# A change to a kernel

A Trainium2 kernel in raw Bass. Each change is traced through the code before it is run; then its result is given, and at the end why.

## The inputs

From the reference program:

~~~python
kernel_name = 'mk_gnn_preln_d2_gnn_r8_a18b32'
~~~

The reference program's inputs, by name, type and shape:

~~~text
x: float32 [6250, 64]
src: int32 [200000]
dst: int32 [200000]
edge_attr_16: float32 [200000, 16]
L0_gnn_msg_w: float32 [3, 144, 64]
L0_gnn_msg_b: float32 [3, 64]
L0_gnn_upd_w: float32 [3, 128, 64]
L0_gnn_upd_b: float32 [3, 64]
L1_gnn_W1: float32 [64, 128]
L1_gnn_b1: float32 [128]
L1_gnn_W2: float32 [128, 64]
L1_gnn_b2: float32 [64]
L1_gnn_t: float32 [1]
~~~

## The kernel

This version passes the check below. Parts that the changes do not touch are left out, as marked.

~~~python
from contextlib import ExitStack
import concourse.bass as bass
from concourse import mybir
P = 128
N = 6250
D = 64
ED = 16
E = 200000
LAYERS = 3
H1 = 128
NT = -(-N // P)
# ... lines 12 to 19 stand in the diff
ROWS = EP // ROW
KEEP_W = EP // P
GROUPS = [(c, min(4, NT - c)) for c in range(0, NT, 4)]
NG = len(GROUPS)
# ... lines 24 to 27 left out
assert FIRST_COPY + NG <= CLEARS and 3 * NG <= NT
EPS_LN = 1e-5
# ... lines 30 to 37 stand in the diff
ACT = mybir.ActivationFunctionType
AX = mybir.AxisListType
assert START_ROWS * D == P * 64 * ZW and ZW <= 2 * 2 * K * 2 * D
def done(w):
# ... lines 42 to 48 stand in the diff
        def ps(name):
            return [ctx.enter_context(nc.psum_tensor(f"{name}{i}", [P, 512], F32)) for i in range(2)]
        def sem(name):
            return ctx.enter_context(nc.semaphore(name))
        table = nc.dram_tensor("table", (NP, D), F32).ap()
        start_rows = nc.dram_tensor("start_rows", (START_ROWS, D), F32).ap()
# ... lines 55 to 68 stand in the diff
        afill = sb("afill", [P, 2, UE])
# ... lines 70 to 76 stand in the diff
        mb_all = sb("mb_all", [P, 2 * D])
        ub_col = sb("ub_col", [D, 1])
# ... lines 79 to 82 left out
        t_col = sb("t_col", [P, 1])
        ident = sb("ident", [P, P])
# ... lines 85 to 87 left out
        node_f = sb("node_f", [P, NT])
# ... lines 89 to 91 left out
        before = sb("before", [P, NT])
# ... lines 93 to 108 left out
        psN, psB, psV, psS = ps("psN"), ps("psB"), ps("psV"), ps("psS")
# ... lines 110 to 112 left out
        def logit(r):
            return big[:, r * HB + 520:r * HB + 520 + UE]
        def expo(r):
# ... lines 116 to 122 stand in the diff
            return afill[:, g % 2, :]
# ... lines 124 to 132 stand in the diff
        zero_ready = sem("zero_ready")
        cleared = [sem(f"cleared{q}") for q in range(3)]
        consts_ready = sem("consts_ready")
        ids_ready = sem("ids_ready")
        v_step = sem("v_step")
# ... lines 138 to 143 left out
        seam_parts = sem("seam_parts")
        seam_reduced = sem("seam_reduced")
# ... lines 146 to 152 stand in the diff
        table_weights_in = sem("table_weights_in")
        edge_weights_in = sem("edge_weights_in")
# ... lines 155 to 158 left out
        tab_mult = sem("tab_mult")
        ab_ready = sem("ab_ready")
        table_stored = sem("table_stored")
        scattered = sem("scattered")
        seam_got = sem("seam_got")
        seam_stored = sem("seam_stored")
# ... lines 165 to 172 stand in the diff
        b_ready = sem("b_ready")
        filled = sem("filled")
        pre_ready = sem("pre_ready")
        m_ready = sem("m_ready")
        s_ready = sem("s_ready")
        s_turned = sem("s_turned")
        so_ready = sem("so_ready")
        s_stored = [sem(f"s_stored{j}") for j in range(2)]
# ... lines 181 to 191 left out
        msg_ready = sem("msg_ready")
        logit_ready = sem("logit_ready")
# ... lines 194 to 199 left out
        weighted_ready = sem("weighted_ready")
        den_ready = sem("den_ready")
        max_stored = [sem(f"max_stored{j}") for j in range(2)]
# ... lines 203 to 215 left out
        first = [s_stored[0], s_stored[1], max_stored[0]] + [s_stored[0], s_stored[1], max_stored[1]]
        clear_marks = []
# ... lines 218 to 224 stand in the diff
        numden_u = numden.rearrange("(h u p k) f -> h u p (k f)", h=2, p=P, k=K)
        max_u = maxima.rearrange("f (u e) -> u f e", e=UE)
# ... lines 227 to 230 left out
        def by_k(tile, k):
            return tile.rearrange("c (p k) -> c k p", k=K)[:, k, :]
# ... lines 233 to 237 left out
        def _(sp):
# ... lines 239 to 242 left out
            sp.dma_start(big[:, 0:KEEP_W].bitcast(I32), dst.rearrange("(p e) -> p e", p=P)).then_inc(dst_loaded, 16)
            sp.dma_start(big[:, 2048:2048 + KEEP_W].bitcast(I32), dst_before.rearrange("(p e) -> p e", p=P)).then_inc(dst_loaded, 16)
            sp.dma_start(row_wide(pre).bitcast(I32), dst_last.partition_broadcast(P)).then_inc(last_loaded, 16)
            sp.dma_start(res[:, :, :], x_v).then_inc(x_loaded, 16)
            sp.dma_start(w1_sb[:, :], w1).then_inc(mlp_loaded, 16)
            sp.dma_start(w2_sb[:, :], w2).then_inc(mlp_loaded, 16)
            sp.dma_start(b1_col[:, :], b1.rearrange("(p a) -> p a", a=1)).then_inc(mlp_loaded, 16)
            sp.dma_start(b2_all[:, :], b2.partition_broadcast(P)).then_inc(mlp_loaded, 16)
            sp.dma_start(t_col[:, :], t.partition_broadcast(P)).then_inc(mlp_loaded, 16)
# ... lines 252 to 268 stand in the diff
                sp.dma_start(wc[ED:2 * ED, D:2 * D], msg_w[l, 2 * D:2 * D + ED, :]).then_inc(edge_weights_in, 16)
                sp.dma_start(wu[:, :], upd_w[l, :, :]).then_inc(upd_weights_in, 16)
                sp.dma_start(ub_col[:, :], upd_b[bass.ds(l, 1), :].rearrange("a f -> f a")).then_inc(upd_weights_in, 16)
                for g, (c0, n) in enumerate(GROUPS):
                    sp.wait_ge(ab_ready, l * NG + g + 1)
                    sp.dma_start(table_v[:, c0:c0 + n, :], ab[:, c0:c0 + n, D:2 * D]).then_inc(table_stored, 16)
                if not isinstance(l, int):
                    table_weights(l + 1)
# ... lines 277 to 309 stand in the diff
                sp.wait_ge(max_stored[r], 16 * (1 + UNITS // 2))
            column = sp.value_load(seam_i[0:1, 1:2], min_val=0, max_val=HALF - 1)
            last_row = numden[HALF:EP, :][bass.ds(column, 1), :].rearrange("a (q f) -> a q f", q=2)
            sp.dma_start(seam_part0, numden[HALF - 1:HALF, :].rearrange("a (q f) -> a q f", q=2)).then_inc(seam_parts_in, 16)
# ... lines 314 to 325 left out
        def _(pool):
# ... lines 327 to 333 left out
            for c in range(NT):
                if c >= 4:
                    pool.wait_ge(row_counted, c - 3)
                pool.indirect_dma_start(
                    out=G[:, c % 4].rearrange("p k h f -> p (k h f)")[:, 0:ROW].bitcast(I32), out_offset=None, in_=dst_rows,
                    in_offset=bass.IndirectOffsetOnAxis(ap=row_i[:, c:c + 1], axis=0)).then_inc(row_got[c % 4], 16)
            pool.wait_ge(seam_parts, 1)
# ... lines 341 to 355 stand in the diff
                    pool.sem_inc(pool_turn, 1)
                    for c in range(c0, c0 + n):
                        pool.indirect_dma_start(
                            out=start_rows, out_offset=bass.IndirectOffsetOnAxis(ap=start_i[:, c:c + 1], axis=0),
                            in_=ab[:, c, 0:D], in_offset=None).then_inc(scattered, 16)
                pool.wait_ge(scattered, l * (16 * NT) + 16 * NT)
                pool.sem_inc(pool_turn, 1)
                pool.indirect_dma_start(
                    out=seam_row[:, :], out_offset=None, in_=start_rows,
                    in_offset=bass.IndirectOffsetOnAxis(ap=seam_i[:, 0:1], axis=0)).then_inc(seam_got, 16)
# ... lines 366 to 375 stand in the diff
                        pool.indirect_dma_start(
                            out=nodes[:, c, D:2 * D], out_offset=None, in_=sums,
                            in_offset=bass.IndirectOffsetOnAxis(ap=end_i[:, c:c + 1], axis=0)).then_inc(agg_got[g], 16)
            with pool.Fori(0, LAYERS - 1) as l:
                round_edges(l)
# ... lines 381 to 388 stand in the diff
                pool.wait_ge(max_stored[r], 16 * (1 + UNITS // 2))
            pool.wait_ge(seam_patched, 16)
            for g, (c0, n) in enumerate(GROUPS):
                for c in range(c0, c0 + n):
                    pool.indirect_dma_start(
                        out=ab[:, c, :], out_offset=None, in_=numden,
                        in_offset=bass.IndirectOffsetOnAxis(ap=end_i[:, c:c + 1], axis=0)).then_inc(agg_got[g], 16)
        @block.scalar
        def _(act):
# ... lines 398 to 404 left out
            def columns(turned, copied, bank, tile, base, g, used=None):
                n = GROUPS[g][1]
                rows = D if tile is table_columns else P
# ... lines 408 to 411 left out
            def store_slot(w, j):
                act.wait_ge(s_stored[j % 2], (w - j) * 16 + 32 * (j // 2) + 32)
            for q in range(CLEARS):
# ... lines 415 to 419 left out
                    nc.scalar.activation(std[:, :], var[:, :], ACT.Sqrt).then_inc(std_ready, 1)
                if FIRST_COPY <= q < FIRST_COPY + NG:
# ... lines 422 to 432 stand in the diff
                        nc.scalar.activation(rows, psS[r][:, :].rearrange("p (k h f) -> p k h f", k=K, h=2),
# ... lines 434 to 440 stand in the diff
                if g >= 2:
                    act.wait_ge(tab_mult, l * NG + (NG + g - 1))
                nc.scalar.activation(table_columns(g)[0:D, 0:n * P], psB[g % 2][0:D, 0:n * P], ACT.Relu,
                                     bias=ub_col[:, 0:1]).then_inc(tab_copied, 1)
            def keep_rows(l, g):
                c0, n = GROUPS[g]
                act.wait_ge(ab_ready, l * NG + (NG + g + 1))
                for a in range(0, n, 2):
                    b = min(2, n - a)
                    ins = nc.scalar.activation(
# ... lines 451 to 463 left out
            for s in range(NG + 2):
# ... lines 465 to 468 left out
                if s >= 2:
                    c0, n = GROUPS[s - 2]
                    act.wait_ge(var_ready, s)
# ... lines 472 to 491 stand in the diff
                rows = So[:, r, :].rearrange("p (h k q f) -> p q k h f", h=2, k=K, q=2)
                for q, bank in ((0, psS[r]), (1, psV[r])):
                    ins = nc.scalar.activation(rows[:, q], bank[:, :].rearrange("p (k h f) -> p k h f", k=K, h=2), ACT.Copy)
                ins.then_inc(so_ready, 1)
                act.wait_ge(so_ready, done(w))
# ... lines 497 to 504 stand in the diff
                        back(*ahead(i, j))
            front(0, 0)
            turn(0, first=True)
# ... lines 508 to 514 stand in the diff
                columns(fin_turned, fin_copied, psN, update_columns, 0, g, fin_hidden)
                act.wait_ge(fin_hidden, g + 1)
                if g >= 2:
                    act.wait_ge(fin_mult, g - 1)
                nc.scalar.activation(m[:, g % 2, 0:n * P], psB[g % 2][:, 0:n * P], ACT.Relu, bias=b1_col[:, 0:1])\
# ... lines 520 to 526 stand in the diff
                c0, n = GROUPS[g]
                if g >= 2:
                    pe.wait_ge(copied, base + g - 1)
                for c in range(n):
                    ins = pe.transpose(bank[g % 2][:, c * P:(c + 1) * P], nodes[:, c0 + c, :], ident[:, :])
                ins.then_inc(turned, 1)
            def make_table(base, g, last=False):
# ... lines 534 to 541 left out
                for c in range(GROUPS[g][1]):
                    x_t = table_columns(g)[0:D, c * P:(c + 1) * P]
                    if last:
                        ins = pe.matmul(psS[g % 2][:, c * D:(c + 1) * D], x_t, ident[0:D, 0:D], start=True, stop=True)
                    else:
                        ins = pe.matmul(table_bank(g, c)[:, c % 2 * 3 * D:(c % 2 + 1) * 3 * D], x_t, wtab[:, :],
# ... lines 548 to 559 left out
            for s in range(NG + 1):
                if s < NG:
# ... lines 562 to 587 stand in the diff
                            ins = pe.transpose(psS[r][:, k * P:(k + 1) * P], by_k(sT[:, r, :], k), ident[:, :])
                        ins.then_inc(s_turned, 1)
            with pe.Fori(0, LAYERS - 1) as l:
# ... lines 591 to 605 left out
            pe.wait_ge(upd_weights_in, LAYERS * 32)
            for s in range(NG + 2):
                if s < NG:
                    pe.wait_ge(agg_ready, (LAYERS - 1) * NG + s + 1)
                    turn_nodes(upd_turned, upd_copied, psN, (LAYERS - 1) * NG, s)
                if 1 <= s < NG + 1:
                    update(LAYERS - 1, s - 1)
                if s >= 2:
# ... lines 614 to 639 stand in the diff
                turn(i)
            turn(TURNS - 1, last=True)
            pe.wait_ge(mlp_loaded, 80)
            def last_product(g):
# ... lines 644 to 646 left out
                for c in range(GROUPS[g][1]):
                    ins = pe.matmul(psV[g % 2][:, c * D:(c + 1) * D], m[:, g % 2, c * P:(c + 1) * P], w2_sb[:, :],
# ... lines 649 to 664 left out
        def _(dve):
            steps = [0]
            def step(ins):
                steps[0] += 1
                ins.then_inc(v_step, 1)
                dve.wait_ge(v_step, steps[0])
# ... lines 671 to 705 left out
            nc.vector.tensor_copy(wtab[:, 2 * D:3 * D], ident[0:D, 0:D]).then_inc(identity_copied, 1)
            dve.wait_ge(x_loaded, 16)
            layer_norm(1).then_inc(h_ready, 1)
            def copy_table(base, g):
                c0, n = GROUPS[g]
                dve.wait_ge(tab_mult, base + g + 1)
                for a in range(0, n, 2):
                    b = min(2, n - a)
                    ins = nc.vector.tensor_tensor(ab[:, c0 + a:c0 + a + b, :],
# ... lines 715 to 721 stand in the diff
                    dve.wait_ge(row_counted, c - 1)
                nc.vector.scalar_tensor_tensor(
                    out=m[:, c % 2, 0:ROW], in0=G[:, c % 4].rearrange("p k h f -> p (k h f)")[:, 0:ROW].bitcast(I32),
                    scalar=node_f[:, c:c + 1], in1=sT[:, 0, 0:ROW],
                    op0=ALU.is_le, op1=ALU.mult, accum_out=upto[:, c:c + 1]).then_inc(row_counted, 1)
                if c % 3 == 2 and c // 3 < NG:
                    copy_table(0, c // 3)
            dve.wait_ge(row_counted, NT)
# ... lines 730 to 733 left out
            tt, ts = nc.vector.tensor_tensor, nc.vector.tensor_scalar
# ... lines 735 to 752 left out
            step(ts(seam_all[:, 0:1], seam_all[:, 0:1], float(HALF), None, ALU.add))
# ... lines 754 to 780 stand in the diff
                dve.wait_ge(seam_spread, l + 1)
            def take_sums(l, g):
                c0, n = GROUPS[g]
                agg = nodes[:, c0:c0 + n, D:2 * D]
                dve.wait_ge(agg_got[g], l * (16 * n) + 16 * n)
# ... lines 786 to 791 stand in the diff
                for s in range(NG + 2):
                    if s + 1 < NG:
# ... lines 794 to 799 stand in the diff
                rg, lo, hi = res[:, c0:c0 + n, :], nodes[:, c0:c0 + n, 0:D], nodes[:, c0:c0 + n, D:2 * D]
                mg, vg = mean[:, c0:c0 + n], var[:, c0:c0 + n]
                dve.wait_ge(tab_mult, LAYERS * NG + g + 1)
                tt(rg, rg, psS[g % 2][:, 0:n * D].rearrange("p (c f) -> p c f", c=n), ALU.add).then_inc(res_ready, 1)
# ... lines 804 to 810 left out
            def norm_end(g):
# ... lines 812 to 816 left out
                ts(ab[:, c0:c0 + n, 0:D], lo, 0.0, EPS_MSG, ALU.max, ALU.add).then_inc(msg_ready, 1)
                dve.wait_ge(msg_ready, g + 1)
                step(ts(lo, lo, 0.0, None, ALU.max))
            take_sums(LAYERS - 1, 0)
            for s in range(NG + 3):
                if s + 1 < NG:
                    take_sums(LAYERS - 1, s + 1)
                if 2 <= s < NG + 2:
# ... lines 825 to 837 stand in the diff
                dve.wait_ge(pen_ready, done(v))
                nc.vector.tensor_tensor_scan(run_max(r, 1, UE + 1), pre[:, r, :], logit(r), run_max(r, 0, 1),
                                             ALU.add, ALU.max).then_inc(max_ready, 1)
                dve.wait_ge(max_ready, done(v))
                tt(expo(r)[:, 0:UE], run_max(r, 0, UE), run_max(r, 1, UE + 1), ALU.subtract).then_inc(fall_ready, 1)
                tt(expo(r)[:, UE:2 * UE], logit(r), run_max(r, 1, UE + 1), ALU.subtract)
# ... lines 844 to 853 stand in the diff
                dve.wait_ge(weighted_ready, done(v))
                nc.vector.tensor_tensor_scan(sT[:, r, :], expo(r)[:, 0:UE], weighted(r),
# ... lines 856 to 866 stand in the diff
            turn(TURNS - 1, last=True)
# ... lines 868 to 873 left out
            tt(seam_max, seam_max, top.broadcast_to([1, 2, D]), ALU.subtract).then_inc(seam_diff, 1)
# ... lines 875 to 881 left out
            for g, (c0, n) in enumerate(GROUPS):
# ... lines 883 to 888 left out
                if g >= 3:
                    dve.wait_ge(fin_mult, g - 2)
                    tt(res[:, c0 - 12:c0 - 8, :], res[:, c0 - 12:c0 - 8, :],
                       psV[(g - 3) % 2][:, 0:4 * D].rearrange("p (c f) -> p c f", c=4), ALU.add).then_inc(fin_done, 1)
            for g in range(NG - 3, NG):
                c0, n = GROUPS[g]
                dve.wait_ge(fin_mult, g + 1)
                tt(res[:, c0:c0 + n, :], res[:, c0:c0 + n, :],
                   psV[g % 2][:, 0:n * D].rearrange("p (c f) -> p c f", c=n), ALU.add).then_inc(fin_done, 1)
def kernel(**inputs):
    import numpy as np
    import concourse.bacc as bacc
# ... lines 901 to 907 stand in the diff
    attr[:E] = inputs["edge_attr_16"]
    attr = np.ascontiguousarray(attr.reshape(2, HALF, ED).transpose(0, 2, 1)).reshape(2 * ED, HALF)
# ... lines 910 to 916 stand in the diff
        "b2": inputs["L1_gnn_b2"], "t": inputs["L1_gnn_t"],
# ... lines 918 to 925 left out
~~~

## The check

Each version is built for the chip and then run in the instruction-level simulator with its race detector on. The run must end, and the outputs must be finite and agree with the reference within bounds. A version can fail by a data race, a semaphore race, a deadlock, NaN or inf, wrong values, a read of memory that it has not written, or a refusal by the build. The simulator fills memory that was never written with NaN and refuses most reads of bytes that still belong to an earlier tile.

## Change 1, to the kernel above

~~~diff
--- before.py
+++ after.py
@@ -12,8 +12,15 @@
 NP = NT * P
 K = 4
 UE = P * K
-TURNS = -(-E // (2 * UE * 4))
-UNITS = 4 * TURNS
+LAP = 7
+LAPS = 2
+TURN = LAPS * LAP
+TURNS = -(-E // (2 * UE * TURN))
+ALL_LAPS = LAPS * TURNS
+UNITS = TURN * TURNS
+FETCHED = LAP - 1
+SLOTS = LAPS * FETCHED
+PAD = LAP * UE
 HALF = UNITS * UE
 EP = 2 * HALF
 ROW = 256
@@ -30,8 +37,15 @@
 EPS_MSG = 1e-7
 FAR = 1.0e38
 WEIGHTS_CLEAR = 4
-CREDIT = 4
+CREDIT = 16
+OH_SLOTS = 14
+PIECES = 3
+LATE = (10, 10, 10, 10, 9, 0, 0)
+assert UNITS * 2 * UE >= E and LATE[-1] == 0 and sum(LATE) == LAP * LAP == NT
+assert (LAPS * NT) % OH_SLOTS == 0 and CREDIT > OH_SLOTS and CREDIT > TURN
 F32 = mybir.dt.float32
+BF16 = mybir.dt.bfloat16
+I16 = mybir.dt.int16
 I32 = mybir.dt.int32
 U8 = mybir.dt.uint8
 ALU = mybir.AluOpType
@@ -42,7 +56,19 @@
     return w + 1 + CREDIT
 def freed(w, slots):
     return w - slots + 1 + CREDIT
-def build(nc, x, src, dst, dst_before, dst_last, attr, msg_w, msg_b, upd_w, upd_b, w1, b1, w2, b2, t, out):
+def dense(j):
+    return j % LAP == LAP - 1
+def slot(j):
+    return j - j // LAP
+def back_to(j):
+    if dense(j):
+        return LAP
+    return 3 if j % LAP >= 3 else 4
+def oh_at(q, a):
+    return (q * NT + a) % OH_SLOTS
+def late_steps(x):
+    return range(sum(LATE[:x]), sum(LATE[:x + 1]))
+def build(nc, x, src, src_rows, dst, dst_before, dst_last, attr, msg_w, msg_b, upd_w, upd_b, w1, b1, w2, b2, t, out):
     with ExitStack() as ctx:
         def sb(name, shape, dt=F32):
             return ctx.enter_context(nc.sbuf_tensor(name, shape, dt))
@@ -55,14 +81,14 @@
         sums = nc.dram_tensor("sums", (EP, D), F32).ap()
         numden = nc.dram_tensor("numden", (EP, 2 * D), F32).ap()
         maxima = nc.dram_tensor("maxima", (2 * D, HALF), F32).ap()
-        keep_d = nc.dram_tensor("keep_d", (EP,), U8).ap()
+        keep_d = nc.dram_tensor("keep_d", (2, HALF + PAD), U8).ap()
         bounds_d = nc.dram_tensor("bounds_d", (NP + 1,), F32).ap()
-        keep = sb("keep", [P, HALF], U8)
+        keep = sb("keep", [P, LAPS, PAD], U8)
         nodes = sb("nodes", [P, NT, 2 * D])
         big = sb("big", [P, NT * 2 * D])
         ab = big[:, :].rearrange("p (c f) -> p c f", c=NT)
         res = sb("res", [P, NT, D])
-        G = sb("G", [P, 4, K, 2, D])
+        G = sb("G", [P, SLOTS, K, 2, D])
         V = sb("V", [P, 2, K, 2, D])
         At = sb("At", [2 * ED, 2, UE])
         So = sb("So", [P, 2, 2 * K * 2 * D])
@@ -70,7 +96,11 @@
         pre = sb("pre", [P, 2, UE])
         m = sb("m", [P, 2, UE])
         sT = sb("sT", [P, 2, UE])
-        idx = sb("idx", [P, 4, 2 * K], I32)
+        idx = sb("idx", [P, LAPS, FETCHED * 2 * K], I32)
+        near = sb("near", [P, 2 * UE], I32)
+        away = sb("away", [P, LAPS, 2 * UE], I16)
+        oh = sb("oh", [P, OH_SLOTS, 2 * UE], BF16)
+        pieces = sb("pieces", [P, NT, PIECES, D], BF16)
         wtab = sb("wtab", [D, 3 * D])
         wc = sb("wc", [2 * ED, 2 * D])
         wu = sb("wu", [2 * D, D])
@@ -116,7 +146,10 @@
             return big[:, r * HB + 1040:r * HB + 1040 + 2 * UE]
         def weighted(r):
             return big[:, r * HB + 2064:r * HB + 2064 + UE]
-        psM = psB + psN
+        psD, psK = psN
+        psM = psB + [psK]
+        def message_bank(j):
+            return psD if dense(j) else psM[slot(j) % 3]
         def update_columns(g):
             return V[:, g % 2].rearrange("p k h f -> p (k h f)")
         def table_columns(g):
@@ -124,9 +157,9 @@
         def table_bank(g, c):
             return (psS, psV)[c // 2][g % 2]
         def after(i, j):
-            return (i, j + 1) if j < 3 else (i + 1, 0)
+            return (i, j + 1) if j < TURN - 1 else (i + 1, 0)
         def ahead(i, j):
-            return (i, j - 1) if j > 0 else (i - 1, 3)
+            return (i, j - 1) if j > 0 else (i - 1, TURN - 1)
         x_loaded = sem("x_loaded")
         dst_loaded = sem("dst_loaded")
         last_loaded = sem("last_loaded")
@@ -146,7 +179,14 @@
         index_ready = sem("index_ready")
         keep_ready = sem("keep_ready")
         keep_stored = sem("keep_stored")
-        keep_loaded = sem("keep_loaded")
+        keep_padded = sem("keep_padded")
+        keep_loaded = [sem(f"keep_loaded{q}") for q in range(LAPS)]
+        near_loaded = sem("near_loaded")
+        away_ready = sem("away_ready")
+        oh_ready = sem("oh_ready")
+        oh_used = sem("oh_used")
+        residue = sem("residue")
+        pieces_ready = sem("pieces_ready")
         var_ready = sem("var_ready")
         std_ready = sem("std_ready")
         h_ready = sem("h_ready")
@@ -165,8 +205,8 @@
         pool_turn = sem("pool_turn")
         pe_turn = sem("pe_turn")
         dve_turn = sem("dve_turn")
-        idx_ready = [sem(f"idx_ready{j}") for j in range(4)]
-        gathered = [sem(f"gathered{j}") for j in range(4)]
+        idx_ready = [sem(f"idx_ready{q}") for q in range(LAPS)]
+        gathered = [sem(f"gathered{g}") for g in range(SLOTS)]
         attr_ready = [sem(f"attr_ready{j}") for j in range(2)]
         v_ready = [sem(f"v_ready{j}") for j in range(2)]
         v_turned = sem("v_turned")
@@ -218,7 +258,9 @@
         for q in range(CLEARS):
             s = first[q] if q < 6 else cleared[q % 3]
             clear_marks.append((s, 16 * (1 + sum(s is a for a, _ in clear_marks))))
-        src_u = src.rearrange("(u p k) -> u p k", p=P, k=2 * K)
+        src_l = src.rearrange("(l p k) -> l p k", p=P, k=FETCHED * 2 * K)
+        keep_l = keep_d.rearrange("h (l e) -> h l e", e=PAD)
+        rows_l = src_rows.rearrange("(l e) -> l e", e=2 * UE)
         attr_u = attr.rearrange("c (u e) -> u c e", e=UE)
         start_u = start_rows[0:EP, :].rearrange("(h u p k) f -> h u p k f", h=2, p=P, k=K)
         sums_u = sums.rearrange("(h u p k) f -> h u p (k f)", h=2, p=P, k=K)
@@ -252,17 +294,28 @@
             sp.wait_ge(v_step, WEIGHTS_CLEAR)
             table_weights(0)
             sp.wait_ge(keep_ready, 1)
-            sp.dma_start(keep_d.rearrange("(p e) -> p e", p=P), big[:, 4096:4096 + KEEP_W // 4].bitcast(U8)).then_inc(keep_stored, 16)
-            sp.wait_ge(keep_stored, 16)
+            for h in range(2):
+                sp.dma_start(keep_d[h, 0:HALF].rearrange("(p e) -> p e", p=D),
+                             big[D * h:D * h + D, 4096:4096 + KEEP_W // 4].bitcast(U8)).then_inc(keep_stored, 16)
+            sp.wait_ge(keep_stored, 32)
+            for h in range(2):
+                sp.dma_start(keep_d[h, HALF:HALF + PAD].rearrange("(a e) -> a e", a=16),
+                             keep_d[h, 0:PAD].rearrange("(a e) -> a e", a=16)).then_inc(keep_padded, 16)
+            sp.wait_ge(keep_padded, 32)
             sp.wait_ge(v_step, 1)
             sp.dma_start(bounds_d[0:1].rearrange("(a b) -> a b", a=1), zero_col[:, :]).then_inc(bounds_stored, 16)
             sp.wait_ge(upto_ready, 1)
             sp.dma_start(bounds_d[1:NP + 1].rearrange("(p c) -> p c", p=P), upto[:, :]).then_inc(bounds_stored, 16)
             sp.wait_ge(bounds_stored, 32)
             sp.dma_start(before[:, :], bounds_d[0:NP].rearrange("(p c) -> p c", p=P)).then_inc(bounds_loaded, 16)
-            def load_idx(w, i, j):
-                sp.wait_ge(b_ready, freed(w, 4))
-                sp.dma_start(idx[:, j, :], src_u[i * 4 + j]).then_inc(idx_ready[j], 16)
+            def load_idx(n, q):
+                sp.dma_start(idx[:, q, :], src_l[n]).then_inc(idx_ready[q], 16)
+            def load_keep(n, q):
+                for h in range(2):
+                    sp.dma_start(keep[D * h:D * h + D, q, :],
+                                 keep_l[h, n].partition_broadcast(D)).then_inc(keep_loaded[q], 16)
+            def load_near(n):
+                sp.dma_start(near[:, :], rows_l[n].partition_broadcast(P)).then_inc(near_loaded, 16)
             def round_edges(l):
                 sp.wait_ge(tab_mult, l * NG + NG)
                 sp.dma_start(wc[0:ED, 0:D], msg_w[l, 2 * D:2 * D + ED, :]).then_inc(edge_weights_in, 16)
@@ -277,33 +330,46 @@
                 sp.wait_ge(seam_got, l * 16 + 16)
                 sp.dma_start(start_rows[HALF:HALF + 1, :], seam_row[0:1, :]).then_inc(seam_stored, 16)
                 with sp.Fori(0, TURNS) as i:
-                    for j in range(4):
-                        w = (l * TURNS + i) * 4 + j
-                        load_idx(w, i, j)
+                    for j in range(TURN):
+                        w, q = (l * TURNS + i) * TURN + j, j // LAP
+                        if j % LAP == 1:
+                            sp.wait_ge(s_ready, freed(w, 2))
+                            load_keep(i * LAPS + (q + 1), 1 - q)
+                            sp.wait_ge(b_ready, freed(w, 2))
+                            load_idx(i * LAPS + (q + 1), 1 - q)
+                            sp.wait_ge(away_ready, (l * TURNS + i) * LAPS + (q + 1))
+                            load_near(i * LAPS + (q + 1))
                         sp.wait_ge(b_ready, freed(w, 2))
-                        sp.dma_start(At[:, j % 2, :], attr_u[i * 4 + j]).then_inc(attr_ready[j % 2], 16)
+                        sp.dma_start(At[:, j % 2, :], attr_u[i * TURN + j]).then_inc(attr_ready[j % 2], 16)
                         sp.wait_ge(seam_stored, l * 16 + 16)
                         sp.wait_ge(v_turned, freed(w, 2))
                         for h in range(2):
-                            sp.dma_start(V[:, j % 2, :, h, :], start_u[h, i * 4 + j]).then_inc(v_ready[j % 2], 16)
+                            sp.dma_start(V[:, j % 2, :, h, :], start_u[h, i * TURN + j]).then_inc(v_ready[j % 2], 16)
                 for r in range(2):
-                    sp.wait_ge(s_stored[r], l * (64 * TURNS) + (64 * TURNS + 32))
+                    sp.wait_ge(s_stored[r], l * (16 * UNITS) + (16 * UNITS + 32))
                 sp.dma_start(seam_sum[:, :], sums[HALF - 1, :].partition_broadcast(P)).then_inc(seam_loaded, 16)
+            load_idx(0, 0)
+            load_near(0)
+            load_keep(0, 0)
             all_cleared(sp)
-            for h in range(2):
-                for q in range(4):
-                    a, w = q * (HALF // 4), HALF // 4
-                    sp.dma_start(keep[D * h:D * h + D, a:a + w],
-                                 keep_d[h * HALF + a:h * HALF + a + w].partition_broadcast(D)).then_inc(keep_loaded, 16)
             with sp.Fori(0, LAYERS - 1) as l:
                 round_edges(l)
             round_edges(LAYERS - 1)
             for g, (c0, n) in enumerate(GROUPS):
                 sp.wait_ge(msg_ready, g + 1)
                 sp.dma_start(table_v[:, c0:c0 + n, :], ab[:, c0:c0 + n, 0:D]).then_inc(table_stored, 16)
-            with sp.Fori(0, TURNS) as i:
-                for j in range(4):
-                    load_idx((i + LAYERS * TURNS) * 4 + j, i, j)
+            def turn(i, last=False):
+                for q in range(LAPS - 1 if last else LAPS):
+                    v = i * TURN + q * LAP
+                    sp.wait_ge(s_ready, done(v + LAYERS * UNITS))
+                    load_keep(i * LAPS + (q + 1), 1 - q)
+                    sp.wait_ge(b_ready, done(v + LAYERS * UNITS))
+                    load_idx(i * LAPS + (q + 1), 1 - q)
+                    sp.wait_ge(away_ready, (i + LAYERS * TURNS) * LAPS + (q + 1))
+                    load_near(i * LAPS + (q + 1))
+            with sp.Fori(0, TURNS - 1) as i:
+                turn(i)
+            turn(TURNS - 1, last=True)
             W = (LAYERS + 1) * UNITS
             for r in range(2):
                 sp.wait_ge(s_stored[r], 32 * (1 + W // 2))
@@ -341,15 +407,17 @@
             pool.partition_all_reduce(seam_all[:, :], seam_part[:, :], P, bass.bass_isa.ReduceOp.add).then_inc(seam_reduced, 1)
             pool.wait_ge(index_ready, 2)
             all_cleared(pool)
-            def fetch(w, j):
-                pool.wait_ge(idx_ready[j], (w - j) * 4 + 16)
+            def fetch(t, j):
+                q, g, c = j // LAP, slot(j), (j % LAP) * 2 * K
+                pool.wait_ge(idx_ready[q], t * 16 + 16)
+                pool.wait_ge(b_ready, freed(t * TURN + j, TURN))
                 pool.sem_inc(pool_turn, 1)
                 for k in range(K):
                     for h in range(2):
                         pool.indirect_dma_start(
-                            out=G[:, j, k, h, :], out_offset=None, in_=table,
-                            in_offset=bass.IndirectOffsetOnAxis(ap=idx[:, j, 2 * k + h:2 * k + h + 1], axis=0))\
-                            .then_inc(gathered[j], 16)
+                            out=G[:, g, k, h, :], out_offset=None, in_=table,
+                            in_offset=bass.IndirectOffsetOnAxis(ap=idx[:, q, c + 2 * k + h:c + 2 * k + h + 1], axis=0))\
+                            .then_inc(gathered[g], 16)
             def round_edges(l):
                 for g, (c0, n) in enumerate(GROUPS):
                     pool.wait_ge(ab_ready, l * NG + g + 1)
@@ -366,10 +434,11 @@
                 pool.wait_ge(table_stored, l * (16 * NG) + 16 * NG)
                 pool.sem_inc(pool_turn, 1)
                 with pool.Fori(0, TURNS) as i:
-                    for j in range(4):
-                        fetch((l * TURNS + i) * 4 + j, j)
+                    for j in range(TURN):
+                        if not dense(j):
+                            fetch(l * TURNS + i, j)
                 for r in range(2):
-                    pool.wait_ge(s_stored[r], l * (64 * TURNS) + (64 * TURNS + 32))
+                    pool.wait_ge(s_stored[r], l * (16 * UNITS) + (16 * UNITS + 32))
                 pool.sem_inc(pool_turn, 1)
                 for g, (c0, n) in enumerate(GROUPS):
                     for c in range(c0, c0 + n):
@@ -381,8 +450,9 @@
             round_edges(LAYERS - 1)
             pool.wait_ge(table_stored, 16 * NG * (LAYERS + 1))
             with pool.Fori(0, TURNS) as i:
-                for j in range(4):
-                    fetch((i + LAYERS * TURNS) * 4 + j, j)
+                for j in range(TURN):
+                    if not dense(j):
+                        fetch(i + LAYERS * TURNS, j)
             W = (LAYERS + 1) * UNITS
             for r in range(2):
                 pool.wait_ge(s_stored[r], 32 * (1 + W // 2))
@@ -422,11 +492,11 @@
                     columns(tab_turned, tab_copied, psN, table_columns, 0, q - FIRST_COPY, tab_mult)
             def round_edges(l):
                 with act.Fori(0, TURNS) as i:
-                    for j in range(4):
-                        w, r = (l * TURNS + i) * 4 + j, j % 2
+                    for j in range(TURN):
+                        w, r = (l * TURNS + i) * TURN + j, j % 2
                         act.wait_ge(pre_ready, done(w))
-                        act.wait_ge(s_ready, freed(w, 2))
-                        nc.scalar.activation(m[:, r, :], pre[:, r, :], ACT.Relu).then_inc(m_ready, 1)
+                        act.wait_ge(s_ready, freed(w, 1))
+                        nc.scalar.activation(psK[:, :], pre[:, r, :], ACT.Relu).then_inc(m_ready, 1)
                         act.wait_ge(s_turned, done(w))
                         store_slot(w, j)
                         rows = So[:, r, 0:2 * K * D].rearrange("p (h k f) -> p k h f", h=2, k=K)
@@ -434,7 +504,7 @@
                                              ACT.Copy).then_inc(so_ready, 1)
                         act.wait_ge(so_ready, done(w))
                         for h in range(2):
-                            act.dma_start(sums_u[h, i * 4 + j], So[:, r, h * K * D:(h + 1) * K * D]).then_inc(s_stored[r], 16)
+                            act.dma_start(sums_u[h, i * TURN + j], So[:, r, h * K * D:(h + 1) * K * D]).then_inc(s_stored[r], 16)
             def update_and_table(l, g):
                 n = GROUPS[g][1]
                 act.wait_ge(upd_mult, l * NG + g + 1)
@@ -472,20 +542,25 @@
                     nc.scalar.activation(std[:, c0:c0 + n], var[:, c0:c0 + n], ACT.Sqrt).then_inc(std_ready, 1)
             act.wait_ge(mlp_loaded, 80)
             def front(i, j):
-                v, r = i * 4 + j, j % 2
-                act.wait_ge(b_ready, done(v + LAYERS * UNITS))
+                v, r, q, x = i * TURN + j, j % 2, j // LAP, j % LAP
+                if dense(j):
+                    act.wait_ge(oh_used, ((i + LAYERS * TURNS) * LAPS + (q + 1)) * NT + CREDIT)
+                else:
+                    act.wait_ge(b_ready, done(v + LAYERS * UNITS))
                 act.wait_ge(diff_ready, freed(v, 2))
-                nc.scalar.activation(logit(r), psM[j][:, :], ACT.Copy, scale=t_col[:, 0:1]).then_inc(logit_ready, 1)
-                nc.scalar.activation(pre[:, r, :], keep[:, bass.ds(v * UE, UE)], ACT.Copy,
+                nc.scalar.activation(logit(r), message_bank(j)[:, :], ACT.Copy, scale=t_col[:, 0:1]).then_inc(logit_ready, 1)
+                if x == 0:
+                    act.wait_ge(keep_loaded[q], (i + LAYERS * TURNS) * 32 + 32)
+                nc.scalar.activation(pre[:, r, :], keep[:, q, x * UE:(x + 1) * UE], ACT.Copy,
                                      scale=FAR, bias=-FAR).then_inc(pen_ready, 1)
             def middle(i, j):
-                v, r = i * 4 + j, j % 2
+                v, r = i * TURN + j, j % 2
                 act.wait_ge(diff_ready, done(v))
                 nc.scalar.activation(expo(r), expo(r), ACT.Exp).then_inc(exp_ready, 1)
                 act.wait_ge(max_ready, done(v))
                 act.dma_start(max_u[v], run_max(r, 1, UE + 1)).then_inc(max_stored[r], 16)
             def back(i, j):
-                v, r = i * 4 + j, j % 2
+                v, r = i * TURN + j, j % 2
                 w = v + LAYERS * UNITS
                 act.wait_ge(s_turned, done(w))
                 store_slot(w, j)
@@ -497,8 +572,8 @@
                 for h in range(2):
                     act.dma_start(numden_u[h, v], So[:, r, h * K * 2 * D:(h + 1) * K * 2 * D]).then_inc(s_stored[r], 16)
             def turn(i, first=False, last=False):
-                for j in range(4):
-                    if not (last and j == 3):
+                for j in range(TURN):
+                    if not (last and j == TURN - 1):
                         front(*after(i, j))
                     middle(i, j)
                     if not (first and j == 0):
@@ -508,7 +583,7 @@
             with act.Fori(1, TURNS - 1) as i:
                 turn(i)
             turn(TURNS - 1, last=True)
-            back(TURNS - 1, 3)
+            back(TURNS - 1, TURN - 1)
             act.wait_ge(seam_diff, 1)
             nc.scalar.activation(seam_f, seam_max, ACT.Exp).then_inc(seam_exp, 1)
             for g, (c0, n) in enumerate(GROUPS):
@@ -520,7 +595,7 @@
                     .then_inc(fin_relu, 1)
         @block.tensor
         def _(pe):
-            for s in (v_turned, b_ready, s_turned):
+            for s in (v_turned, b_ready, s_turned, oh_used):
                 pe.sem_inc(s, CREDIT)
             pe.wait_ge(consts_ready, 1)
             def turn_nodes(turned, copied, bank, base, g):
@@ -562,26 +637,44 @@
                     turn_nodes(tab_turned, tab_copied, psN, 0, s)
                 if s >= 1:
                     make_table(0, s - 1)
+            def pick(t, q, a):
+                n = oh_at(q, a)
+                pe.wait_ge(oh_ready, (t * LAPS + q) * NT + a + 1)
+                for s in range(PIECES):
+                    for h in range(2):
+                        ins = pe.matmul(psD[D * h:D * h + D, :], pieces[:, a, s, :], oh[:, n, h * UE:(h + 1) * UE],
+                                        start=(a == 0 and s == 0), stop=False, skip_group_check=True)
+                ins.then_inc(oh_used, 1)
             def round_edges(l):
                 pe.wait_ge(edge_weights_in, l * 32 + 32)
                 pe.wait_ge(ab_ready, l * NG + NG)
+                pe.wait_ge(pieces_ready, l + 1)
                 pe.sem_inc(pe_turn, 1)
                 with pe.Fori(0, TURNS) as i:
-                    for j in range(4):
-                        w, r = (l * TURNS + i) * 4 + j, j % 2
+                    for j in range(TURN):
+                        t = l * TURNS + i
+                        w, r, q, x = t * TURN + j, j % 2, j // LAP, j % LAP
                         pe.wait_ge(v_ready[r], (w - j) * 16 + 32 * (j // 2) + 32)
                         pe.wait_ge(filled, freed(w, 2))
                         for k in range(K):
                             ins = pe.transpose(by_k(psV[r][:, :], k), V[:, r, k].rearrange("p h f -> p (h f)"), ident[:, :])
                         ins.then_inc(v_turned, 1)
                         pe.wait_ge(attr_ready[r], (w - j) * 8 + 16 * (j // 2) + 16)
-                        pe.wait_ge(pre_ready, freed(w, 2))
-                        pe.matmul(psB[r][:, :], wc[:, :], At[:, r, :], start=True, stop=False)
-                        pe.wait_ge(gathered[j], (w - j) * 32 + 128)
-                        for k in range(K):
-                            ins = pe.matmul(by_k(psB[r][:, :], k), G[:, j, k].rearrange("p h f -> p (h f)"), ident[:, :],
-                                            start=False, stop=(k == K - 1))
-                        ins.then_inc(b_ready, 1)
+                        if not dense(j):
+                            pe.wait_ge(pre_ready, freed(w, 2))
+                            pe.matmul(psB[r][:, :], wc[:, :], At[:, r, :], start=True, stop=False)
+                            pe.wait_ge(gathered[slot(j)], t * 128 + 128)
+                            for k in range(K):
+                                ins = pe.matmul(by_k(psB[r][:, :], k), G[:, slot(j), k].rearrange("p h f -> p (h f)"), ident[:, :],
+                                                start=False, stop=(k == K - 1))
+                            ins.then_inc(b_ready, 1)
+                        if x == 0:
+                            pe.wait_ge(pre_ready, freed(w, 1))
+                        for a in range(x * LAP, (x + 1) * LAP):
+                            pick(t, q, a)
+                        if dense(j):
+                            pe.matmul(psD[:, :], wc[:, :], At[:, r, :], start=False, stop=True, skip_group_check=True)\
+                                .then_inc(b_ready, 1)
                         pe.wait_ge(s_ready, done(w))
                         pe.wait_ge(so_ready, freed(w, 2))
                         for k in range(K):
@@ -614,26 +707,37 @@
                     make_table(LAYERS * NG, s - 2, last=True)
             pe.wait_ge(res_ready, NG)
             def front(i, j):
-                v = i * 4 + j
-                pe.wait_ge(gathered[j], i * 128 + (LAYERS * TURNS * 128 + 128))
-                pe.wait_ge(weighted_ready, freed(v, 4))
-                pe.wait_ge(logit_ready, freed(v, 4))
+                v = i * TURN + j
+                pe.wait_ge(gathered[slot(j)], i * 128 + (LAYERS * TURNS * 128 + 128))
+                pe.wait_ge(weighted_ready, freed(v, back_to(j)))
+                pe.wait_ge(logit_ready, freed(v, back_to(j)))
                 for k in range(K):
-                    ins = pe.transpose(by_k(psM[j][:, :], k), G[:, j, k].rearrange("p h f -> p (h f)"), ident[:, :])
+                    ins = pe.transpose(by_k(message_bank(j)[:, :], k), G[:, slot(j), k].rearrange("p h f -> p (h f)"), ident[:, :])
                 ins.then_inc(b_ready, 1)
+            def picks(i, j):
+                q, x = j // LAP, j % LAP
+                if x == 0:
+                    pe.wait_ge(weighted_ready, freed(i * TURN + j, 1))
+                    pe.wait_ge(logit_ready, freed(i * TURN + j, 1))
+                for a in late_steps(x):
+                    pick(i + LAYERS * TURNS, q, a)
             def back(i, j):
-                w, r = i * 4 + j + LAYERS * UNITS, j % 2
+                w, r = i * TURN + j + LAYERS * UNITS, j % 2
                 pe.wait_ge(s_ready, done(w))
                 pe.wait_ge(so_ready, freed(w, 2))
                 for tile, bank in ((sT, psS[r]), (afill, psV[r])):
                     for k in range(K):
                         ins = pe.transpose(bank[:, k * P:(k + 1) * P], by_k(tile[:, r, :], k), ident[:, :])
+                        if j % LAP == LAP - 3 and tile is sT and k == 0:
+                            ins.then_inc(b_ready, 1)
                 ins.then_inc(s_turned, 1)
             def turn(i, last=False):
-                for j in range(4):
-                    if not (last and j >= 2):
+                for j in range(TURN):
+                    if not dense(j + 2) and not (last and j >= TURN - 2):
                         front(*after(*after(i, j)))
+                    picks(i, j)
                     back(i, j)
+            pe.wait_ge(pieces_ready, LAYERS + 1)
             front(0, 0)
             front(0, 1)
             with pe.Fori(0, TURNS - 1) as i:
@@ -715,7 +819,7 @@
                                                   table_bank(g, a)[:, 0:3 * D * b].rearrange("p (c f) -> p c f", c=b)[:, :, 0:2 * D],
                                                   mb_all[:, :].unsqueeze(1).broadcast_to([P, b, 2 * D]), ALU.add)
                 ins.then_inc(ab_ready, 1)
-            dve.wait_ge(keep_stored, 16)
+            dve.wait_ge(keep_stored, 32)
             for c in range(NT):
                 dve.wait_ge(row_got[c % 4], 16 * (c // 4 + 1))
                 if c >= 2:
@@ -754,27 +858,59 @@
             nc.vector.tensor_copy(seam_i[:, :], seam_all[:, :]).then_inc(index_ready, 1)
             def tiles(a, c0, n):
                 return a[:, c0:c0 + n].unsqueeze(2).broadcast_to([P, n, D])
+            def spread(n, q):
+                dve.wait_ge(near_loaded, n * 16 + 16)
+                ts(away[:, q, :], near[:, :], node_f[:, 0:1], None, ALU.subtract).then_inc(away_ready, 1)
+            def hot(t, q, a):
+                n = (t * LAPS + q) * NT + a
+                if a == 0:
+                    dve.wait_ge(away_ready, t * LAPS + q + 1)
+                dve.wait_ge(oh_used, freed(n, OH_SLOTS))
+                ts(oh[:, oh_at(q, a), :], away[:, q, :], float(a), None, ALU.is_equal).then_inc(oh_ready, 1)
+            def split(value, ready, count, used):
+                rest = nodes[:, :, D:2 * D]
+                first, second, third = (pieces[:, :, s, :] for s in range(PIECES))
+                dve.wait_ge(ready, count)
+                dve.wait_ge(tab_mult, used)
+                step(nc.vector.tensor_copy(first, value))
+                step(tt(rest, value, first, ALU.subtract))
+                step(nc.vector.tensor_copy(second, rest))
+                tt(third, rest, second, ALU.subtract).then_inc(pieces_ready, 1)
+            spread(0, 0)
+            for a in range(LAP):
+                hot(0, 0, a)
             def round_edges(l):
                 nc.vector.memset(afill[:, 1, UE - 1:UE], 0.0).then_inc(reset, 1)
                 nc.vector.memset(sT[:, 1, UE - 1:UE], 0.0).then_inc(reset, 1)
-                dve.wait_ge(keep_loaded, 128)
                 dve.wait_ge(reset, l * 2 + 2)
                 dve.sem_inc(dve_turn, 1)
                 with dve.Fori(0, TURNS) as i:
-                    for j in range(4):
-                        w, r = (l * TURNS + i) * 4 + j, j % 2
-                        kept = keep[:, bass.ds((i * 4 + j) * UE, UE)]
+                    for j in range(TURN):
+                        t = l * TURNS + i
+                        w, r, q, x = t * TURN + j, j % 2, j // LAP, j % LAP
+                        kept = keep[:, q, x * UE:(x + 1) * UE]
+                        ti, tj = after(t, j)
+                        next_hot = [(ti, tj // LAP, tj % LAP * LAP + a) for a in range(LAP)]
+                        if x == 0:
+                            dve.wait_ge(keep_loaded[q], t * 32 + 32)
                         dve.wait_ge(v_turned, done(w))
                         nc.vector.tensor_tensor_scan(afill[:, r, :], kept, psV[r][:, :], afill[:, 1 - r, UE - 1:UE],
                                                      ALU.mult, ALU.add).then_inc(filled, 1)
                         dve.wait_ge(filled, done(w))
                         dve.wait_ge(b_ready, done(w))
-                        nc.vector.tensor_tensor(pre[:, r, :], afill[:, r, :], psB[r][:, :], ALU.add).then_inc(pre_ready, 1)
+                        nc.vector.tensor_tensor(pre[:, r, :], afill[:, r, :], (psD if dense(j) else psB[r])[:, :], ALU.add)\
+                            .then_inc(pre_ready, 1)
+                        for a in next_hot[:3]:
+                            hot(*a)
                         dve.wait_ge(m_ready, done(w))
                         dve.wait_ge(s_turned, freed(w, 2))
-                        nc.vector.tensor_tensor_scan(sT[:, r, :], kept, m[:, r, :], sT[:, 1 - r, UE - 1:UE],
+                        nc.vector.tensor_tensor_scan(sT[:, r, :], kept, psK[:, :], sT[:, 1 - r, UE - 1:UE],
                                                      ALU.mult, ALU.add).then_inc(s_ready, 1)
                         dve.wait_ge(s_ready, done(w))
+                        for a in next_hot[3:]:
+                            hot(*a)
+                        if x == 4:
+                            spread(t * LAPS + (q + 1), 1 - q)
                 dve.wait_ge(seam_loaded, l * 16 + 16)
                 nc.vector.tensor_tensor(ab[:, :, 0:D], tiles(cross, 0, NT),
                                         seam_sum[:, :].unsqueeze(1).broadcast_to([P, NT, D]), ALU.mult).then_inc(seam_spread, 1)
@@ -786,6 +922,7 @@
                 tt(agg, agg, tiles(has, c0, n), ALU.mult).then_inc(masked, 1)
                 dve.wait_ge(masked, l * NG + g + 1)
                 tt(agg, agg, ab[:, c0:c0 + n, 0:D], ALU.add).then_inc(agg_ready, 1)
+            split(ab[:, :, D:2 * D], ab_ready, NG, NG)
             with dve.Fori(0, LAYERS - 1) as l:
                 round_edges(l)
                 take_sums(l, 0)
@@ -794,6 +931,7 @@
                         take_sums(l, s + 1)
                     if s >= 2:
                         copy_table(l * NG + NG, s - 2)
+                split(ab[:, :, D:2 * D], ab_ready, l * NG + 2 * NG, l * NG + 2 * NG)
             round_edges(LAYERS - 1)
             def norm_start(g):
                 c0, n = GROUPS[g]
@@ -825,13 +963,15 @@
                     norm_start(s - 2)
                 if s >= 3:
                     norm_end(s - 3)
+            split(ab[:, :, 0:D], msg_ready, NG, LAYERS * NG + NG)
+            dve.wait_ge(pieces_ready, LAYERS + 1)
             dve.wait_ge(table_stored, 16 * NG * (LAYERS + 1))
             step(nc.vector.memset(run_max(1, UE, UE + 1), -FAR))
             step(nc.vector.memset(sT[:, 1, UE - 1:UE], 0.0))
             step(nc.vector.memset(afill[:, 1, UE - 1:UE], 0.0))
             def front(i, j):
-                v, r = i * 4 + j, j % 2
-                dve.wait_ge(max_stored[r], i * 32 + 16 * (j // 2) + 16)
+                v, r = i * TURN + j, j % 2
+                dve.wait_ge(max_stored[r], i * (8 * TURN) + 16 * (j // 2) + 16)
                 nc.vector.tensor_copy(run_max(r, 0, 1), run_max(1 - r, UE, UE + 1)).then_inc(carry_ready, 1)
                 dve.wait_ge(carry_ready, done(v))
                 dve.wait_ge(logit_ready, done(v))
@@ -844,10 +984,10 @@
                 dve.wait_ge(fall_ready, done(v))
                 tt(expo(r)[:, 0:UE], expo(r)[:, 0:UE], pre[:, r, :], ALU.add).then_inc(diff_ready, 1)
             def back(i, j):
-                v, r = i * 4 + j, j % 2
+                v, r = i * TURN + j, j % 2
                 w = v + LAYERS * UNITS
                 dve.wait_ge(exp_ready, done(v))
-                tt(weighted(r), expo(r)[:, UE:2 * UE], psM[j][:, :], ALU.mult).then_inc(weighted_ready, 1)
+                tt(weighted(r), expo(r)[:, UE:2 * UE], message_bank(j)[:, :], ALU.mult).then_inc(weighted_ready, 1)
                 dve.wait_ge(s_turned, freed(w, 2))
                 nc.vector.tensor_tensor_scan(afill[:, r, :], expo(r)[:, 0:UE], expo(r)[:, UE:2 * UE],
                                              afill[:, 1 - r, UE - 1:UE], ALU.mult, ALU.add).then_inc(den_ready, 1)
@@ -856,11 +996,20 @@
                                              sT[:, 1 - r, UE - 1:UE], ALU.mult, ALU.add).then_inc(s_ready, 1)
                 dve.wait_ge(den_ready, done(v))
                 dve.wait_ge(s_ready, done(w))
+            def late_hot(i, j):
+                q, x = j // LAP, j % LAP
+                for a in late_steps(x):
+                    hot(i + LAYERS * TURNS, q, a)
             def turn(i, last=False):
-                for j in range(4):
-                    if not (last and j == 3):
+                for j in range(TURN):
+                    if not (last and j == TURN - 1):
                         front(*after(i, j))
+                        late_hot(*after(i, j))
                     back(i, j)
+                    if j % LAP == 4 and not (last and j // LAP == LAPS - 1):
+                        spread((i + LAYERS * TURNS) * LAPS + (j // LAP + 1), 1 - j // LAP)
+            for a in range(LAP, LATE[0]):
+                hot(LAYERS * TURNS, 0, a)
             front(0, 0)
             with dve.Fori(0, TURNS - 1) as i:
                 turn(i)
@@ -901,7 +1050,9 @@
     from concourse.bass_utils import run_bass_kernel_spmd
     src = np.zeros((EP,), np.int32)
     src[:E] = inputs["src"]
-    src = np.ascontiguousarray(src.reshape(2, UNITS, P, K).transpose(1, 2, 3, 0)).reshape(-1)
+    laps = src.reshape(2, ALL_LAPS, LAP, P, K)[:, :, :FETCHED].transpose(1, 3, 2, 4, 0).reshape(ALL_LAPS, -1)
+    rows = src.reshape(2, ALL_LAPS, LAP, UE)[:, :, FETCHED].transpose(1, 0, 2).reshape(ALL_LAPS, -1)
+    src, src_rows = (np.concatenate([a, a[:1]]).reshape(-1) for a in (laps, rows))
     dst = np.full((EP,), N, np.int32)
     dst[:E] = inputs["dst"]
     attr = np.zeros((EP, ED), np.float32)
@@ -910,7 +1061,7 @@
     x = np.zeros((NP, D), np.float32)
     x[:N] = inputs["x"]
     arrays = {
-        "x": x, "src": src, "dst": dst, "dst_before": np.concatenate([np.full((1,), -1, np.int32), dst[:-1]]), "dst_last": dst[ROW - 1::ROW], "attr": attr,
+        "x": x, "src": src, "src_rows": src_rows, "dst": dst, "dst_before": np.concatenate([np.full((1,), -1, np.int32), dst[:-1]]), "dst_last": dst[ROW - 1::ROW], "attr": attr,
         "msg_w": inputs["L0_gnn_msg_w"], "msg_b": inputs["L0_gnn_msg_b"],
         "upd_w": inputs["L0_gnn_upd_w"], "upd_b": inputs["L0_gnn_upd_b"],
         "w1": inputs["L1_gnn_W1"], "b1": inputs["L1_gnn_b1"], "w2": inputs["L1_gnn_W2"],
~~~

### Trace

1. The diff in order.
 - Constants: LAP=7, LAPS=2, TURN=14, TURNS=ceil(200000/14336)=14, UNITS=196, HALF=100352, CREDIT=16, OH_SLOTS=14; NT=49, NG=13.
 - Helpers `dense`, `slot`, `back_to`, `oh_at`, `late_steps`; new input `src_rows`.
 - `keep_d` becomes [2, HALF+PAD], `keep` two laps, `G` 12 slots, `idx` two laps; new `near`, `away`, `oh`, `pieces`.
 - `psN` is split into `psD` (dense bank) and `psK`; `psM = psB + [psK]`.
 - Semaphores: `keep_loaded`, `idx_ready`, `gathered` become lists; `near_loaded`, `away_ready`, `oh_ready`, `oh_used`, `pieces_ready` and `keep_padded` are new.
 - SP: padded keep store, lap loads. Pool: `fetch` skips dense units. ACT: relu goes to `psK`; `front` reads `message_bank`. PE: `pick` matmuls into `psD`. DVE: `spread`, `hot`, `split`, with `split` before, inside and after the layer loop. Host: `laps` and `rows` arrays.

2. Does the space fit? `keep` shrinks from 100352 to 7168 bytes a partition, 93184 freed. Added are G 16384, idx 256, near 4096, away 4096, oh 28672 and pieces 18816, in all 72320. SBUF use falls. PSUM still has eight banks.

3. Do the shapes agree? `keep_l` has (100352+3584)/3584 = 29 laps. The host appends `a[:1]`, so `src_l` and `src_rows` also have 29. `keep_d[h, 0:HALF]` with p=64 gives 1568 bytes a row, equal to 392 fp32 words. The laps transpose gives (lap, p, unit, k, h), matching `c + 2 * k + h` with c = (j%7)*8. `rows` gives (lap, h, e), matching `oh[:, n, h * UE:(h + 1) * UE]`. All agree.

4. Can a lap load overwrite live data? `freed(w, 2)` = w+15 = `done(w-2)`. At x=1 that is the dense unit of the preceding lap, the last reader of slot 1-q in `keep`; for `idx`, its gathers have been consumed by then. Keep counts: preload 32 for t=0; at j=8 of turn 0 it rises to 64, and t=1 waits for 1*32+32 = 64. In the last turn lap 28 is loaded, a copy of lap 0, for the next layer. `near` is reloaded only after `away_ready` shows that its spread is finished. These close.

5. Can the one-hot ring deadlock? In a round, unit j makes the seven entries for j+1. `hot` waits `freed(n, 14)` = `done(n-14)`, the picks of unit j-1, which PE issues before waiting on `s_ready` of j-1. In the last phase, j=0 makes a=10..19; a=19 needs pick 5, which `picks(0, 0)` performs before `back`. At j=6, a=9 of the next lap needs old pick 44, already issued by x=4. No cycle appears.

6. Are banks reused safely? Non-dense slots rotate over three banks. j=3 follows j=0 (back 3); j=7 is slot 6 and follows slot 3, j=3 (back 4); j=10 is slot 9 and follows slot 6, j=7 (back 3); j=14 follows j=10 (back 4). `back_to` gives exactly these. `psD` is restarted at x=0 after `freed(w, 1)` = `done(w-1)` on `pre_ready`, or on `weighted_ready` and `logit_ready`. `psK` is rewritten only after `s_ready` of w-1. Closed.

7. Is the accumulation in `psD` right? The two starts, h=0 and h=1, write partitions 0-63 and 64-127, in different quadrants. The Trainium skill's PSUM page says `first_mm` clears bits per bank and written quadrants, so neither start clears the other's sums. In `pick` both operands are bf16, output fp32; the last phase lacks `stop=True`, and that page says `last_mm` has no observable effect on hardware.

8. Do the `b_ready` counts stay whole? In the last phase the dense unit has no PE `front`; `back` at j=4 and j=11 adds one in its place, exactly where `front` of 6 and 13 is skipped. ACT's dense `front` waits on `oh_used` for all 49 picks. The sequence of counts holds.

9. `split` contains three `step(...)` calls:
 `step(nc.vector.tensor_copy(first, value))`, `step(tt(rest, value, first, ALU.subtract))`, `step(nc.vector.tensor_copy(second, rest))`.
 `step` does `steps[0] += 1`, `ins.then_inc(v_step, 1)`, `dve.wait_ge(v_step, steps[0])`. The target is a Python integer fixed when the code is traced. One call stands inside `with dve.Fori(0, LAYERS - 1) as l:`. Is that loop unrolled, so that each trip gets its own integers? The code treats a Fori index as not an integer: `if not isinstance(l, int): table_weights(l + 1)`. Every other wait in the loop is written with `l`, such as `dve.wait_ge(masked, l * NG + g + 1)`. So the body is traced once and run for l=0 and l=1.

10. By hand: let S be the count after the first `split`. Trip l=0 waits S+1, S+2, S+3, each met by its own instruction, and leaves v_step=S+3. Trip l=1 emits the same three instructions and again waits S+1, S+2, S+3. All three waits pass immediately. Then `tt(rest, value, first, ...)` reads `pieces[:, :, 0, :]` while the copy writing it need not have finished; `tensor_copy(second, rest)` and the final `tt(third, rest, second, ...)` likewise.

11. Could DVE queue order close it? No printed wait lies between these instructions except the satisfied ones. The VectorE page states that the drain does not make a same-engine read-after-write safe, and that consecutive ops were measured reading stale tails. The passing code waits after each such dependence for that reason. The accesses to `pieces` and `nodes[:, :, D:2 * D]` are therefore unordered.

12. Does the lag persist? After the loop v_step is S+6 while `steps[0]` is S+3. Later `step` calls in `norm_end`, in the final `split` and in the memsets each wait three short, so they too fail to wait for their own instruction. The final split's chain is unordered as well.

13. Are the other edges of `split` ordered? Its write to `nodes` waits on `tab_mult`, after PE's transposes. PE waits `pieces_ready, l + 1` before picking. Pool's gather into `nodes` follows `s_stored`, which depends on those picks. The fault is confined to the step waits.

14. Weighing: the ring, lap loads and banks close, and nothing printed points to a build refusal or a cycle. The stale `v_step` target is met on every run, in the second trip of the layer loop, before any output exists. The forecast is a data race on `pieces` and `nodes` between consecutive VectorE instructions. Stale values would be a consequence met later.

Verdict before the run: it fails with a data race (chance of passing: 6 in 100).

### Result

The version failed with a data race.

~~~text
RaceCondition: Single-core race (core 0)
READ(pieces) without proper synchronization with prior op WRITE(pieces) which is DVE instruction #4260, but this READ is only synchronized with DVE instructions through #4259.
Prior Instruction I-11912 : DVE TensorCopy wait:S[tab_mult]>=R[DVE_tmp_11906] out=[dt.bfloat16@pieces_set:[[9408, 128], [192, 49], [1, 64]]] in=[dt.float32@big_set+64:[[6272, 128], [128, 49], [1, 64]]]  update:S[v_step]++1
Current Instruction I-11914 : DVE TensorTensor wait:S[v_step]>=80 out=[dt.float32@nodes_set+64:[[6272, 128], [128, 49], [1, 64]]] in=[dt.float32@big_set+64:[[6272, 128], [128, 49], [1, 64]], dt.bfloat16@pieces_set:[[9408, 128], [192, 49], [1, 64]]] op=AluOpType.subtract  update:S[v_step]++1
~~~

## Trying a fix

Steps 9 and 10 found this: I-11912 writes `pieces` inside the Fori body, and I-11914 waits for the fixed `v_step` target 80, already passed on the second trip. The repair can supply targets that grow with `l`; the unused semaphore `residue` can carry them, leaving `v_step` level.

~~~diff
--- before.py
+++ after.py
@@ -868,12 +868,15 @@
                 dve.wait_ge(oh_used, freed(n, OH_SLOTS))
                 ts(oh[:, oh_at(q, a), :], away[:, q, :], float(a), None, ALU.is_equal).then_inc(oh_ready, 1)
-            def split(value, ready, count, used):
+            def split(n, value, ready, count, used):
                 rest = nodes[:, :, D:2 * D]
                 first, second, third = (pieces[:, :, s, :] for s in range(PIECES))
                 dve.wait_ge(ready, count)
                 dve.wait_ge(tab_mult, used)
-                step(nc.vector.tensor_copy(first, value))
-                step(tt(rest, value, first, ALU.subtract))
-                step(nc.vector.tensor_copy(second, rest))
+                nc.vector.tensor_copy(first, value).then_inc(residue, 1)
+                dve.wait_ge(residue, n * 3 + 1)
+                tt(rest, value, first, ALU.subtract).then_inc(residue, 1)
+                dve.wait_ge(residue, n * 3 + 2)
+                nc.vector.tensor_copy(second, rest).then_inc(residue, 1)
+                dve.wait_ge(residue, n * 3 + 3)
                 tt(third, rest, second, ALU.subtract).then_inc(pieces_ready, 1)
             spread(0, 0)
@@ -923,5 +926,5 @@
                 dve.wait_ge(masked, l * NG + g + 1)
                 tt(agg, agg, ab[:, c0:c0 + n, 0:D], ALU.add).then_inc(agg_ready, 1)
-            split(ab[:, :, D:2 * D], ab_ready, NG, NG)
+            split(0, ab[:, :, D:2 * D], ab_ready, NG, NG)
             with dve.Fori(0, LAYERS - 1) as l:
                 round_edges(l)
@@ -932,5 +935,5 @@
                     if s >= 2:
                         copy_table(l * NG + NG, s - 2)
-                split(ab[:, :, D:2 * D], ab_ready, l * NG + 2 * NG, l * NG + 2 * NG)
+                split(l + 1, ab[:, :, D:2 * D], ab_ready, l * NG + 2 * NG, l * NG + 2 * NG)
             round_edges(LAYERS - 1)
             def norm_start(g):
@@ -964,5 +967,5 @@
                 if s >= 3:
                     norm_end(s - 3)
-            split(ab[:, :, 0:D], msg_ready, NG, LAYERS * NG + NG)
+            split(LAYERS, ab[:, :, 0:D], msg_ready, NG, LAYERS * NG + NG)
             dve.wait_ge(pieces_ready, LAYERS + 1)
             dve.wait_ge(table_stored, 16 * NG * (LAYERS + 1))
~~~

Calls 0, 1, 2 and 3 of `split` each add three to `residue`, and their targets run 1 to 12, so every wait names its own instruction and none can be unreachable. `v_step` and `steps[0]` agree again in `norm_end` and the memsets. No new storage or semaphore is added. The remaining risk is a fault that the early stop hid, in the last phase or in the numbers; the trace found those edges closed. Chance of passing: 80 in 100.

The patched version passed the check.

The run confirms the cure: with targets that follow `n`, the race on `pieces` is gone and the phases behind it pass in the simulator; the patched version was not run on a chip. Each new wait replaces one that `step` gave, so no order is added beyond need and no part of the change is given up. The message prints no trip, but its target shows it: on the first trip the count 80 is reached only by the increment of I-11912 itself, so only the second trip can pass that wait early. No other printed place needs mending.

## Why change 1 failed

A wait in a runtime loop for an increment made anew on each trip, on a semaphore that is never lowered, orders that trip's instruction only if its target grows with the trip; a Python integer does not grow. A fixed target is still right for work that was done once before the loop. The rule comes from the code and from the Trainium skill's VectorE page: the drain does not make a same-engine read-after-write safe, and stale tails were measured on trn2. Before the change, no printed `step` call stood inside a `Fori`. A chip could therefore be harmed too; not run.

The trace in hindsight. Steps 9 and 10 decided it and hold, as does the lag of three that step 12 counts. TURNS=14, UNITS=196, HALF=100352, 29 laps and the SBUF additions of 72320 bytes also hold. One detail of step 1 is false: `idx_ready` and `gathered` do not become lists, since the kernel before the change already has them as lists of four; only `keep_loaded` becomes one, and the other two change length to 2 and 12. Nothing later rests on it. Steps 4 to 8 and 13 are supported by the pass of the patched version, which leaves the lines they treat untouched apart from the chain in `split`. The lag of step 12 reaches no message, since the run stopped earlier; the patched version does not have it, because `split` no longer touches `v_step`.

To carry over. When a helper that counts its waits in a Python integer is called inside a runtime loop, recount its target on the second trip: where the semaphore is never lowered, a constant already reached does not order what the new trip issues, and every later call of the helper waits short as well.
